# A change to a kernel

A Trainium2 kernel in raw Bass. Each change is traced through the code before it is run; then its result is given, and at the end why.

## The inputs

The reference program's inputs, by name, type and shape:

~~~text
x: float32 [625, 1024]
src: int32 [10625]
dst: int32 [10625]
edge_type_8: int32 [10625]
edge_weight: float32 [10625]
L0_gnn_W: float32 [1024, 1024]
L0_mix_Wq: float32 [1024, 1024]
L0_mix_Wk: float32 [1024, 1024]
L0_mix_Wv: float32 [1024, 1024]
L0_mix_proj: float32 [1024, 256]
L0_ffn_router_w: float32 [1024, 16]
L0_ffn_router_b: float32 [16]
L0_ffn_w_gate: float32 [16, 1024, 1408]
L0_ffn_w_up: float32 [16, 1024, 1408]
L0_ffn_w_down: float32 [16, 1408, 1024]
L0_ffn_sw_gate: float32 [1024, 1408]
L0_ffn_sw_up: float32 [1024, 1408]
L0_ffn_sw_down: float32 [1408, 1024]
L1_gnn_weight: float32 [8, 1024, 1024]
L1_gnn_root: float32 [1024, 1024]
L1_gnn_bias: float32 [1024]
L1_gnn_w_gate: float32 [2048, 1024]
L1_gnn_b_gate: float32 [1024]
L1_mix_Wqkv: float32 [1024, 3072]
L1_mix_bqkv: float32 [3072]
L1_mix_Wout: float32 [1024, 1024]
L1_mix_bout: float32 [1024]
L1_mix_omega: float32 [64, 256]
L1_ffn_w_router: float32 [1024, 8]
L1_ffn_w1: float32 [8, 1024, 64]
L1_ffn_w3: float32 [8, 1024, 64]
L1_ffn_w2: float32 [8, 64, 1024]
L1_ffn_ws1: float32 [1024, 64]
L1_ffn_ws3: float32 [1024, 64]
L1_ffn_ws2: float32 [64, 1024]
~~~

## The kernel

This version passes the check below. Parts that the changes do not touch are left out, as marked.

~~~python
import concourse.bass as bass
from concourse import mybir
ALU = mybir.AluOpType
ACT = mybir.ActivationFunctionType
F32 = mybir.dt.float32
F32R = mybir.dt.float32r
BF16 = mybir.dt.bfloat16
I32 = mybir.dt.int32
U32 = mybir.dt.uint32
U16 = mybir.dt.uint16
I16 = mybir.dt.int16
AX = mybir.AxisListType.X
N, D, T, TP = 625, 1024, 5, 125
# ... lines 14 to 50 left out
    def wait_ge(self, sig, *key):
        v = sig.n if not key else sig.at.get(key[0], 0) if self.counting else sig.at[key[0]]
        if v > self.had.get(sig.name, 0):
            self.e.wait_ge(sig.sem, v)
            self.had[sig.name] = v
# ... lines 56 to 89 left out
    def before(self, key, i=None):
# ... lines 91 to 157 left out
def ts(e, out, x, s1, s2, op0, op1=None):
    return e.tensor_scalar(out, x, s1, s2, op0) if op1 is None else e.tensor_scalar(out, x, s1, s2, op0, op1)
def stt(e, out, x, s, y, op0, op1):
    return e.scalar_tensor_tensor(out=out, in0=x, scalar=s, in1=y, op0=op0, op1=op1)
def lo_of(e, lo, src, hi):
    return e.tensor_tensor(lo, src, hi.bitcast(F32), ALU.subtract)
# ... lines 164 to 169 left out
class Program:
# ... lines 171 to 194 left out
    def memory(self, nc):
# ... lines 196 to 254 left out
        for i, n in enumerate(("s1", "s2")):
# ... lines 256 to 259 left out
        for i, n in enumerate(("s3", "s4")):
# ... lines 261 to 288 left out
        at("xn", R1, 5120)
# ... lines 290 to 404 left out
    def s(self, name):
        if name not in self.sigs:
            self.sigs[name] = Sig(self.nc, name)
        return self.sigs[name]
    def landed(self, name):
        name = "landed_" + RAWS.get(name, name)
        if name not in self.sigs:
            self.sigs[name] = Sig(self.nc, name, 16)
        return self.sigs[name]
    def weights(self):
# ... lines 415 to 433 left out
        def unit(i, region):
# ... lines 435 to 437 left out
            elif kind == "up":
# ... lines 439 to 576 left out
    def sync(self, e):
# ... lines 578 to 585 left out
        for c in self.W.all:
# ... lines 587 to 600 left out
            elif c.region == 1 and c.raw in ("er0", "er1"):
                q.wait_ge(self.s("aggregated"), T - 1)
            elif c.region == 1:
                q.wait_ge(self.s("product"), self.last0)
                q.wait_ge(*self.low(self.last0))
            elif c.region == 2:
                q.wait_ge(*self.low(self.last1))
            elif c.region == 3:
# ... lines 609 to 630 left out
    def a_place(self, q, c):
        if c.over:
            q.wait_ge(self.s("product"), c.over.key)
        elif c.key in (("rw1", 0), ("zgate", 1, 0, 3)):
            q.wait_ge(self.s("x_with"), ("bg", T - 1))
        elif c.key == ("w1", 0):
            q.wait_ge(self.s("summed"), (NW - 1, 1))
        elif c.region == 3:
            q.wait_ge(self.s("product"), ("block", 7, {"ws0": 4, "ws1": 12}[c.slot]))
        elif c.region == 1 and c.slot != "es2":
            q.wait_ge(self.s("x_plus_xn"), T - 1)
            q.wait_ge(self.landed("placed"), 2 * T - 1)
        elif c.region and c.slot:
# ... lines 644 to 688 left out
    def t_nat(self, q, name, h, nk, lhs, ready=None, more=(), slot=None, last=None):
# ... lines 690 to 695 left out
        for i in range((nk + 1) // 2):
# ... lines 697 to 702 left out
            for at, (j, t) in enumerate(steps):
# ... lines 704 to 713 left out
                elif at == len(steps) - 1:
# ... lines 715 to 809 left out
        e, m, S = q.e, self.m, self.s("sorted")
# ... lines 811 to 865 left out
    def v_ends(self, q, name, nb, size, scan):
        e, m, ps, S = q.e, self.m, self.ps, self.s("sorted")
# ... lines 868 to 870 left out
        before, total = ps.one(b, TP, 0, nb), ps.one(b, TP, 64, nb)
# ... lines 872 to 881 left out
        tt(e, nch[:, 1:], end[:, 1:], end[:, 0:nb - 1], ALU.subtract).then_inc(*S.up())
        tt(e, base[:, 1:], base[:, 1:], had[:, 0:nb - 1], ALU.subtract).then_inc(*S.up())
# ... lines 884 to 892 left out
        tt(e, nch, end, nch, ALU.subtract).then_inc(*S.up())
# ... lines 894 to 899 left out
        e, S = q.e, self.s("sorted")
# ... lines 901 to 910 left out
        e, m, S = q.e, self.m, self.s("sorted")
# ... lines 912 to 923 left out
        e, S = q.e, self.s("sorted")
# ... lines 925 to 936 left out
        e, m, S = q.e, self.m, self.s("sorted")
# ... lines 938 to 987 left out
    def layernorm_of(self, L):
        return ([self.m["xn"][0:TP, t * D:(t + 1) * D] for t in range(T)] if L == 1 else
                [self.m[f"lnx{t}"][0:TP, :] for t in range(T)] if L in (0, 2) else [self.m[f"lnt{t}"][0:TP, :] for t in range(T)]), L == 0
    def T_free(self, q, L):
        if L == 1:
            q.wait_ge(self.s("aggregated"), T - 1)
        elif L == 2:
            q.wait_ge(self.s("product"), self.last1)
        elif L == 3:
# ... lines 997 to 1036 left out
    def v_layernorm(self, q, L):
        e, m, ps = q.e, self.m, self.ps
        buf, keep = self.layernorm_of(L)
        S = self.s("deviation")
# ... lines 1041 to 1065 left out
        def norm(t):
# ... lines 1067 to 1069 left out
            ts(e, buf[t], x[:, t, :], m["mv"][0:TP, 2 * t:2 * t + 1], rs[:, t:t + 1], ALU.subtract, ALU.mult).then_inc(*self.s("normalized").up((L, t)))
# ... lines 1071 to 1107 left out
        S = self.s("mix0_sums")
# ... lines 1109 to 1357 left out
    def p_adjacency(self, q):
# ... lines 1359 to 1362 left out
        for c in range(NW):
            if c > 11:
                q.wait_ge(self.s("sources_weighted"), ("low", c - 12))
            elif c > 6:
# ... lines 1367 to 1459 left out
    def v_route(self, q, R, step):
        e, m, ps, S = q.e, self.m, self.ps, self.s("routed")
# ... lines 1462 to 1479 left out
        if step == 2:
# ... lines 1481 to 1486 left out
            tt(e, lg, lg, wide(m5), ALU.subtract).then_inc(*S.up((R, "shifted")))
# ... lines 1488 to 1517 left out
        e, m, S = q.e, self.m, self.s("routed")
# ... lines 1519 to 1529 left out
    def v_places(self, q, step):
        e, m, ps, S = q.e, self.m, self.ps, self.s("routed")
# ... lines 1532 to 1541 left out
        if step == 7:
# ... lines 1543 to 1550 left out
            tt(e, sd, sg, sdp, ALU.subtract).then_inc(*S.up())
# ... lines 1552 to 1563 left out
        for t in {8: (0, 1), 9: (2, 3), 10: (4,)}.get(step, ()):
# ... lines 1565 to 1567 left out
            tt(e, self.x[:, c], self.x[:, c], m["xn"][0:TP, c], ALU.add).then_inc(*self.s("x_plus_xn").up(t))
# ... lines 1569 to 1573 left out
    def t_unit(self, q, i):
# ... lines 1575 to 1577 left out
        elif kind == "up":
# ... lines 1579 to 1584 left out
    def a_unit(self, q, i):
# ... lines 1586 to 1593 left out
        elif kind == "up":
# ... lines 1595 to 1602 left out
    def v_unit(self, q, i):
# ... lines 1604 to 1607 left out
        elif kind == "up":
# ... lines 1609 to 1856 left out
    def p_experts(self, q):
# ... lines 1858 to 1860 left out
        for i in range(2 * T):
            q.wait_ge(self.s("normalized"), (1, i // 2))
            to = bass.IndirectOffsetOnAxis(ap=m["sdi"][0:TP, i:i + 1].bitcast(U32), axis=0)
            e.indirect_dma_start(self.ei[:, :], to, m["xn"][0:TP, (i // 2) * D:(i // 2 + 1) * D], None).then_inc(*self.landed("placed").up(i))
# ... lines 1865 to 1882 left out
    def p_keep(self, q):
        for t in range(T):
            q.wait_ge(self.s("normalized"), (2, t))
            for f, g in shares(TP):
                q.e.dma_start(self.d_xn[f:g, t * D:(t + 1) * D], self.m[f"lnx{t}"][f:g, :]).then_inc(*self.landed("kept_rows").up(t))
# ... lines 1888 to 1930 left out
    def v_rows(self, q, c):
        m = self.m
        q.wait_ge(self.s("rows_high"), c)
        stt(q.e, m[f"gl{c % NR}"], m[f"gr{c % NR}"], m["gw"][:, c:c + 1], m[f"gh{c % NH}"].bitcast(F32), ALU.mult, ALU.subtract).then_inc(*self.s("rows_low").up(c))
# ... lines 1935 to 1946 left out
    def p_rows(self, q):
# ... lines 1948 to 1954 left out
        for c in range(NW):
            if c >= NR:
                q.wait_ge(self.s("summed"), (c - NR, 1))
            elif c > 1:
# ... lines 1959 to 2139 left out
    def a_z(self, q, nm, p):
# ... lines 2141 to 2150 left out
        else:
            q.wait_ge(self.landed("kept_rows"), T - 1)
            q.wait_ge(self.s("x_with"), "bout")
# ... lines 2154 to 2257 left out
    def v_attention(self, q):
# ... lines 2259 to 2263 left out
        q.wait_ge(self.landed("kept_rows"), T - 1)
        q.wait_ge(self.s("x_with"), "bout")
# ... lines 2266 to 2301 left out
    def part(self, kh, t):
        return lambda k: self.Tt(4 * kh + k, t)
# ... lines 2304 to 2306 left out
    def jobs(self, n):
        two_of = lambda g, lhs, start, tag=None: [(g, i, lhs(i), start, tag) for i in range(2)]
        return {"B11": two_of("Y", lambda i: self.part(0, i), True) + [("V", 0, self.part(0, 4), True, None)],
                "T1": two_of("Z", lambda i: self.mixed("s1", i), True),
                "T2": two_of("Y", lambda i: self.mixed("s2", i), False, "p1"),
                "B21": two_of("X", lambda i: self.part(1, i), True) + [("V", 0, self.part(1, 4), False, None)],
                "T3": two_of("Y", lambda i: self.mixed("s3", i), False, "u2") + [("V", 1, self.part(0, 4), True, None)],
                "B22": two_of("Z", lambda i: self.mixed("s4", i), False, "c22") + [("V", 1, self.mixed("s5", 0, TP), False, None)],
# ... lines 2315 to 2321 left out
    def t_blocks(self, q, r):
# ... lines 2323 to 2326 left out
        for s, (n, j) in enumerate(STEPS):
# ... lines 2328 to 2339 left out
            for x, k in steps:
                g, i, lhs, start, tag = jobs[x]
                if j == k == 0:
# ... lines 2343 to 2345 left out
                    elif tag:
# ... lines 2347 to 2352 left out
                elif last:
# ... lines 2354 to 2364 left out
    def a_relations(self, q):
# ... lines 2366 to 2375 left out
        for r in range(1, 8):
            for s in range(NSTEP):
                if s + 2 < NSTEP:
                    self.a_block_high(q, r, s + 2)
                elif r < 7:
                    self.a_block_high(q, r + 1, s + 2 - NSTEP)
                elif s == NSTEP - 2:
# ... lines 2383 to 2385 left out
                self.a_block_leaves(q, r, s)
    def a_mixed(self, q, n):
        q.wait_ge(self.s("mixed"), n)
        q.e.activation(self.m[f"s{n}_h"], self.m[f"s{n}"], ACT.Copy).then_inc(*self.s("high").up(("mixed", n)))
    def v_mixed(self, q, n):
        q.wait_ge(self.s("high"), ("mixed", n))
        if n < 3:
            q.wait_ge(self.s("mixed"), 2 * n)
        lo_of(q.e, self.m[f"s{n}_l"], self.m[f"s{n}"], self.m[f"s{n}_h"]).then_inc(*self.s("low").up(("mixed", n)))
    def a_block_high(self, q, r, s):
        n, j = STEPS[s]
        hi, src, _ = self.block(r, s)
        if n[0] == "B":
            q.wait_ge(self.landed(f"{n}_{j}"), r)
        else:
            q.wait_ge(self.s("block_mixed"), (r, n, j))
        over = self.before_block(r, s, 3)
        if over:
            q.wait_ge(self.s("product"), over)
        else:
            q.wait_ge(*((self.s("x_with"), ("xn", T - 1)), (self.s("x_with"), "bout"), (self.s("counted"), 0))[s])
        q.e.activation(hi, src, ACT.Copy).then_inc(*self.s("high").up(("block", r, s)))
    def v_block_low(self, q, r, s):
        hi, src, lo = self.block(r, s)
        q.wait_ge(self.s("high"), ("block", r, s))
        lo_of(q.e, lo, src, hi).then_inc(*self.s("low").up(("block", r, s)))
    def v_block_mixed(self, q, r, n, j):
        m = self.m
        x, y, op = {"T1": ("B12", "B11", ALU.subtract), "T2": ("B22", "T1", ALU.subtract), "T3": ("B12", "B22", ALU.subtract),
                    "T4": ("B21", "T2", ALU.subtract)}[n]
        if r > 1:
            q.wait_ge(self.s("product"), ("block", r - 1, STEPS.index((n, j))))
        elif n in ("T1", "T2") and (n, j) != ("T1", 0):
            q.wait_ge(self.s("product"), ("rel", 0, 1, {("T1", 1): 2, ("T2", 0): 2, ("T2", 1): 3}[n, j]))
        elif (n, j) == ("T4", 0):
            q.wait_ge(self.s("product"), ("rel", 0, 1, 3))
        for z in (x, y):
            if z[0] == "B":
                q.wait_ge(self.landed(f"{z}_{j}"), r)
            else:
                q.wait_ge(self.s("block_mixed"), (r, z, j))
        if n == "T3":
            q.wait_ge(self.s("block_mixed"), (r, "T1", j))
        tt(q.e, m[f"{n}_{j}"], m[f"{x}_{j}"], m[f"{y}_{j}"], op).then_inc(*self.s("block_mixed").up((r, n, j)))
    def y_at(self, h, t):
        return self.m["y"][0:TP, t * D + h * 512:t * D + (h + 1) * 512]
    def a_leave(self, q, h, t):
        q.wait_ge(self.s("product"), ("rel", 0, h, "t", t))
        q.e.activation(self.y_at(h, t), self.ps.one(self.ps.group["rel", 0, h][t], TP), ACT.Copy).then_inc(*self.ps.out(("rel", 0, h), t))
    def a_block_leaves(self, q, r, s):
        ps = self.ps
        copies = {1: ("Y", "p1", [(0, 0), (0, 1)]), 5: ("Y", "u2", [(1, 0), (1, 1)]), 8: ("Y", "u3", [(1, 2), (1, 3)]),
                  9: ("V", None, [(0, 4)]), 11: ("V", None, [(1, 4)]), 13: ("Y", "c21", [(0, 2), (0, 3)])}
        if s not in copies:
            return
        g, tag, places = copies[s]
        for x, (h, t) in enumerate(places):
            i = x if g == "Y" else h
            q.wait_ge(self.s("product"), ("block", r, s, x if g == "Y" else 2))
            q.wait_ge(self.landed(f"y_{t}"), r - 1)
            q.e.activation(self.y_at(h, t), ps.one(ps.group[g, r][i], TP), ACT.Copy).then_inc(*ps.out((g, r), i, tag))
    def v_block_leaves(self, q, r, s):
        ps = self.ps
        sums = {8: ("Z", "c22", "u3", 3, [(1, 2), (1, 3)]), 9: ("X", None, "p1", 9, [(0, 0), (0, 1)]), 11: ("Z", "c12", "u2", 11, [(1, 0), (1, 1)])}
        if s not in sums:
            return
        g, tag, had, step, places = sums[s]
        for i, (h, t) in enumerate(places):
            q.wait_ge(self.s("product"), ("block", r, step, i))
            q.wait_ge(*ps.done(("Y", r), i, had))
            y = self.y_at(h, t)
            tt(q.e, y, ps.one(ps.group[g, r][i], TP), y, ALU.add).then_inc(*ps.out((g, r), i, tag))
    def v_relations(self, q):
        for h in range(2):
            for i in range(4):
                self.v_low(q, ("rel", 0, h, i))
                if h == 0:
                    self.v_edges(q, i)
                    if i > 1:
                        self.v_add(q, 2 * (i - 2))
# ... lines 2466 to 2490 stand in the diff
        self.v_block_mixed(q, 1, "T1", 1)
        self.v_block_low(q, 1, 1)
        self.v_mixed(q, 2)
        for j in range(2):
            self.v_block_mixed(q, 1, "T2", j)
        for r in range(1, 8):
            for s in range(NSTEP):
                if s + 2 < NSTEP:
                    self.v_block_low(q, r, s + 2)
                elif r < 7:
                    self.v_block_low(q, r + 1, s + 2 - NSTEP)
                elif s == NSTEP - 2:
                    self.v_low(q, ("qkv", 8), 1)
                self.v_block_leaves(q, r, s)
                if s < 2:
                    self.v_block_mixed(q, r, "T4", s)
                if s == 0:
                    for j in range(2):
                        self.v_block_mixed(q, r, "T3", j)
                if r == 1 and s in (1, 3, 4):
                    self.v_mixed(q, {1: 3, 3: 4, 4: 5}[s])
                if r == 1 and s > 4 and s % 2:
                    self.v_counts(q, (s - 5) // 2)
                if s > 9 and r < 7:
                    self.v_block_mixed(q, r + 1, *(("T1", 0), ("T1", 1), ("T2", 0), ("T2", 1))[s - 10])
        self.v_weights(q)
        q.e.memset(self.m["sd"][:, 0:1], 1.0).then_inc(*self.s("row_weights").up())
        q.e.tensor_scalar(self.m["gtl"], self.m["gtl"], -1.0, None, ALU.mult).then_inc(*self.s("row_weights").up(1))
    def v_edges(self, q, step):
        e, m = q.e, self.m
        seb = m["seb"].rearrange("p (c f) -> p c f", f=4)
        S = self.s("edge_columns")
        if step == 0:
            q.wait_ge(self.landed("edges_again"), 0)
            ts(e, m["gidx"], seb[:, :, 0], 0.0, None, ALU.max).then_inc(*S.up())
            ts(e, m["gdst"], seb[:, :, 2], 0.0, None, ALU.max).then_inc(*S.up("indices"))
            e.tensor_copy(m["gtl"], seb[:, :, 1]).then_inc(*S.up("targets"))
            tt(e, m["ohr"].rearrange("p (c r) -> p c r", r=8), self.iota[:, 0:8].unsqueeze(1).to_broadcast([128, NW, 8]),
               seb[:, :, 3].unsqueeze(2).to_broadcast([128, NW, 8]), ALU.is_equal).then_inc(*S.up("relations"))
            q.wait_ge(S, "targets")
        n = NCB // 2
        a = step % 2 * n
        tt(e, m[f"csel{step // 2}"].rearrange("p (c n) -> p c n", c=NCB)[:, a:a + n, :], self.iota[:, 0:128].unsqueeze(1).to_broadcast([128, n, 128]),
           m["gtl"][:, step * n:(step + 1) * n].unsqueeze(2).to_broadcast([128, n, 128]), ALU.is_equal).then_inc(*self.s("count_targets").up(step))
    def v_counted(self, q):
        ps = self.ps
        q.wait_ge(self.s("counted"), 0)
        for i in range(2):
            q.e.tensor_copy(self.m["cs"][0:TP, i * NCB * 8:(i + 1) * NCB * 8], ps.one(ps.group["cnt"][i], TP, 0, NCB * 8)).then_inc(*ps.out("cnt", i))
    def v_counts(self, q, t):
        e, m, ps = q.e, self.m, self.ps
        S = self.s("counts")
        cs, ct, inv = m["cs"][0:TP, :], m["ct"][0:TP, :], m["inv"][0:TP, :]
        for i in range(2):
            q.wait_ge(*ps.done("cnt", i))
        by = lambda z: z.rearrange("p (g k) -> p g k", g=NG)
        q.wait_ge(S)
        stt(e, by(ct), m["gblk"][0:TP, :].unsqueeze(2).to_broadcast([TP, NG, GC * 8]), float(t), by(cs), ALU.is_equal, ALU.mult).then_inc(*S.up())
        q.wait_ge(S)
        e.tensor_reduce(inv[:, t * 8:(t + 1) * 8], ct.rearrange("p (c r) -> p r c", r=8), AX, ALU.add).then_inc(*S.up())
        if t == T - 1:
            q.wait_ge(S)
            ts(e, inv, inv, 1.0, None, ALU.max).then_inc(*S.up())
            q.wait_ge(S)
            e.reciprocal(inv, inv).then_inc(*S.up("inv"))
    def v_weights(self, q):
        e, m = q.e, self.m
        by = lambda n: m[n].rearrange("p (c r) -> p c r", r=8)
        q.wait_ge(self.landed("row_weights"), NW - 1)
        tt(e, by("wrow"), by("wrow"), by("ohr"), ALU.mult).then_inc(*self.s("row_weights").up())
        q.wait_ge(self.s("row_weights"))
        e.tensor_reduce(m["gw"], by("wrow"), AX, ALU.add).then_inc(*self.s("row_weights").up(0))
    def p_relations(self, q):
        e, m = q.e, self.m
        q.wait_ge(self.landed("edges"), EC - 1)
# ... lines 2566 to 2571 stand in the diff
        for c in range(NW):
            g = 28 + 2 * c // 3
# ... lines 2574 to 2591 stand in the diff
            q.wait_ge(*self.ps.done(("ln", 2, T - 1), kh, "low"))
        tt(q.e, z, h0, h1, ALU.add).then_inc(*S.up())
        for i, x in enumerate((l0, l1)):
            q.wait_ge(S)
            tt(q.e, z, z, x, ALU.add).then_inc(*S.up(*([5] if i else [])))
    def v_add(self, q, n):
        t = n // 2
        x = rows(self.x, T)[:, t, :]
        if n % 2:
            q.wait_ge(self.landed("row"), "bout")
            q.wait_ge(self.s("x_with"), ("xn", t))
            tt(q.e, x, x, self.m["row"][0:TP, :], ALU.add).then_inc(*self.s("x_with").up(*(["bout"] if t == T - 1 else [])))
        else:
            tt(q.e, x, x, self.m[f"lnx{t}"][0:TP, :], ALU.add).then_inc(*self.s("x_with").up(("xn", t)))
    def a_window(self, q):
        ahead = 2
        for b, key, slot in self.blocks():
            for i in range(10):
                if i == 1:
                    self.a_high(q, key)
                if b == 0 and i > 1:
                    self.a_part(q, i - 2)
                c = self.summed_at.get(slot + i)
                if c == 0:
                    for j in range(ahead):
                        self.a_rows(q, j)
                if c is not None and c + ahead < NW:
                    self.a_rows(q, c + ahead)
                if b >= 18 and i == 9:
                    for t in self.blocks_of_u(b - 16):
                        self.a_turned_u(q, t)
    def v_window(self, q):
        ps = self.ps
        ahead = 2
        self.ud = self.landed("bias_of_u"), 0
        for b, key, slot in self.blocks():
            for i in range(10):
                c = self.summed_at.get(slot + i)
                if i == 2:
                    self.v_low(q, key)
                if b == 0 and i > 1:
                    self.v_part(q, i - 2)
                if c == 0:
                    for j in range(ahead):
                        self.v_rows(q, j)
                if c is not None and c % GC == GC - 1:
                    self.v_sum(q, c // GC)
                if c is not None and c + ahead < NW:
                    self.v_rows(q, c + ahead)
                if b in (3, 7) and i % 2:
                    self.v_root(q, b // 4, i // 2)
                if b in (11, 15) and i % 2:
                    q.wait_ge(self.s("x_with"), "bout")
                    self.v_add_x1(q, ("Wout", (b - 11) // 4), (b - 11) // 4, i // 2)
                if b >= 18 and i == 9:
                    for t in self.blocks_of_u(b - 16):
                        self.v_turned_u(q, t)
            if b == 15:
                self.xd = ps.done(("Wout", 1), T - 1)
    def v_root(self, q, h, t):
        u = self.m["ua"][0:TP, t * D + h * 512:t * D + (h + 1) * 512]
        q.wait_ge(self.s("product"), ("root", h, "t", t))
        q.wait_ge(*self.ud)
        tt(q.e, u, self.ps.one(self.ps.group["root", h][t], TP), u, ALU.add).then_inc(*self.ps.out(("root", h), t))
        self.ud = self.ps.done(("root", h), t)
    def t_gate(self, q):
        ps = self.ps
        for h in range(2):
            group = ("z", h)
            if not h:
                ps.held, ps.next = set(range(8)) - set(self.slot_banks), self.slot_banks[0]
            bs = ps.take(group, T)
            ps.held = set(bs)
            for part in (1, 0):
                for i in range(4):
                    if h and not part and i > 1:
                        if i == 2:
                            self.t_gate_end(q, bs)
                        continue
                    key = ("zgate", h, part, i)
                    hi, lo = self.t_chunk(q, key)
                    first, last = part == 1 and i == 0, part == 0 and i == 3
                    for at, (j, t) in enumerate([(j, t) for j in range(2) for t in range(T)] if not last else [(j, t) for t in range(T) for j in range(2)]):
# ... lines 2675 to 2685 left out
                        elif not last and at == 2 * T - 1:
# ... lines 2687 to 2726 left out
    def v_turned_u(self, q, t):
# ... lines 2728 to 2739 left out
        tt(e, u, u, m["xnk"][0:TP, t * D:(t + 1) * D], ALU.subtract).then_inc(*self.s("tanh_less_x").up(t))
# ... lines 2741 to 2748 left out
    def v_gate(self, q):
        e, m, ps = q.e, self.m, self.ps
        for h in range(2):
# ... lines 2752 to 2756 left out
            for t in range(T):
# ... lines 2758 to 2763 left out
                q.wait_ge(self.s("x_with"), ("bg", t))
# ... lines 2765 to 2772 left out
    def p_gate(self, q):
# ... lines 2774 to 2776 left out
        for t in range(T):
            q.wait_ge(self.s("tanh_less_x"), t)
            if t:
                q.wait_ge(self.s("x_with"), ("bg", t - 1))
            tt(e, tb, m["ua"][0:TP, t * D:(t + 1) * D], m["row"][0:TP, :], ALU.mult).then_inc(*self.s("bias_times").up(t))
            q.wait_ge(self.s("bias_times"), t)
            q.wait_ge(self.s("x_with"))
            tt(e, rows(self.x, T)[:, t, :], rows(self.x, T)[:, t, :], tb, ALU.add).then_inc(*self.s("x_with").up(("bg", t)))
# ... lines 2785 to 2886 left out
        e, m, S = q.e, self.m, self.s("routed")
# ... lines 2888 to 2956 left out
~~~

## The check

Each version is built for the chip and then run in the instruction-level simulator with its race detector on. The run must end, and the outputs must be finite and agree with the reference within bounds. A version can fail by a data race, a semaphore race, a deadlock, NaN or inf, wrong values, a read of memory that it has not written, or a refusal by the build. The simulator fills memory that was never written with NaN and refuses most reads of bytes that still belong to an earlier tile.

## Change 1, to the kernel above

~~~diff
--- before.py
+++ after.py
@@ -2466,25 +2466,13 @@
                 elif i == 0:
                     for t in range(2, T):
                         self.v_add(q, 2 * t)
-                    self.v_halves(q, "s2", 0, 0)
-                    self.v_halves(q, "s1", 0, 2)
-                elif i == 1:
-                    q.wait_ge(self.landed("kept_rows"), T - 1)
-                    q.wait_ge(self.s("x_with"), ("xn", T - 1))
-                    self.v_halves(q, "s4", 1, 2)
-                    self.v_mix(q, "s3", "s1", "s2", ALU.subtract)
-                    self.v_mix(q, "s1", "s1", "s4", ALU.add)
-                    self.v_mix(q, "s2", "s1", "s2", ALU.subtract)
                 elif i == 2:
                     self.v_counted(q)
-                    self.v_halves(q, "s4", 1, 0)
-                    self.v_mix(q, "s4", "s4", "s2", ALU.subtract)
                     for t in range(3):
                         self.v_add(q, 2 * t + 1)
                 else:
                     for t in range(3, T):
                         self.v_add(q, 2 * t + 1)
-                    self.v_last(q)
         self.v_block_mixed(q, 1, "T1", 0)
         self.v_mixed(q, 1)
         self.v_block_low(q, 1, 0)
@@ -2566,6 +2554,17 @@
         e.dma_start(m["seb"], self.d_edges.rearrange("(p c) f -> p (c f)", p=128)).then_inc(*self.landed("edges_again").up(0))
         for f, g in shares(TP):
             e.dma_start(m["row"][f:g, :], self.a["brow"][1, f:g, :]).then_inc(*self.landed("row").up("bout"))
+        self.p_halves(q, "s2", 0, 0)
+        self.p_halves(q, "s1", 0, 2)
+        q.wait_ge(self.landed("kept_rows"), T - 1)
+        q.wait_ge(self.s("x_with"), ("xn", T - 1))
+        self.p_halves(q, "s4", 1, 2)
+        self.p_mix(q, "s3", "s1", "s2", ALU.subtract)
+        self.p_mix(q, "s1", "s1", "s4", ALU.add)
+        self.p_mix(q, "s2", "s1", "s2", ALU.subtract)
+        self.p_halves(q, "s4", 1, 0)
+        self.p_mix(q, "s4", "s4", "s2", ALU.subtract)
+        self.p_last(q)
         q.wait_ge(self.s("counts"), "inv")
         e.dma_start(self.d_inv.rearrange("(t p) r -> p t r", p=TP), m["inv"][0:TP, :].rearrange("p (t r) -> p t r", r=8)).then_inc(*self.landed("inverses").up(0))
         q.wait_ge(self.landed("inverses"), 0)
@@ -2574,18 +2573,18 @@
             q.wait_ge(self.s("low"), ("block", g // NSTEP + 1, g % NSTEP))
             of = bass.IndirectOffsetOnAxis(ap=m["gdst"][:, c:c + 1].bitcast(U32), axis=0)
             e.indirect_dma_start(m["wrow"][:, c * 8:(c + 1) * 8], None, self.d_inv[:, :], of).then_inc(*self.landed("row_weights").up(c))
-    def v_halves(self, q, n, kh, t):
+    def p_halves(self, q, n, kh, t):
         S = self.s("mixed")
         h, l = (self.m["T_" + j].rearrange("p (k n) -> p k n", k=KD)[:, 4 * kh:4 * kh + 4, t * TP:(t + 2) * TP].bitcast(F32) for j in "hl")
         for u in range(t, t + 2):
             q.wait_ge(*self.ps.done(("ln", 2, u), kh, "low"))
         q.wait_ge(S)
         tt(q.e, self.m[n].rearrange("p (k n) -> p k n", k=4), h, l, ALU.add).then_inc(*S.up())
-    def v_mix(self, q, n, x, y, op):
+    def p_mix(self, q, n, x, y, op):
         S = self.s("mixed")
         q.wait_ge(S)
         tt(q.e, self.m[n], self.m[x], self.m[y], op).then_inc(*S.up(int(n[1])))
-    def v_last(self, q):
+    def p_last(self, q):
         S, z = self.s("mixed"), self.m["s5"].rearrange("p (k n) -> p k n", k=4)
         (h0, l0), (h1, l1) = ([self.m["T_" + j].rearrange("p (k n) -> p k n", k=KD)[:, 4 * kh:4 * kh + 4, 4 * TP:N].bitcast(F32) for j in "hl"] for kh in range(2))
         for kh in range(2):
~~~

### Trace

1. The diff, hunk by hunk.
 - Hunk 1, in `v_relations`: removes the Vector calls building `s2`, `s1`, `s4`, `s3` and `s5`, the waits on `landed("kept_rows")` and `x_with ("xn", T - 1)`, and the whole branch header `elif i == 1:`. The headers `elif i == 0:`, `elif i == 2:` and `else:` stay.
 - Hunk 2, in `p_relations`: the same calls, in the same order, on GpSimd, after the `row` DMAs and before the wait for `counts "inv"`.
 - Hunk 3: `v_halves`, `v_mix` and `v_last` become `p_halves`, `p_mix` and `p_last`; bodies unchanged. They touch `T_h`, `T_l`, `s1` to `s5` and the semaphore `mixed`.

2. Operand legality. The moved instructions are `tensor_tensor` adds and subtracts between SBUF tensors: `m["T_h"]`, `m["T_l"]` and `m[n]`. None is PSUM; `ps.done` supplies only a wait. GpSimd can run elementwise work on SBUF. Each partition is read and written by the core that owns it. Legal.

3. Semaphore `mixed`. The printed increments all sit in the three moved functions, so one engine still makes them all, in one order: keys 3, 1, 2, 4, 5. `a_mixed` waits for key n. `v_mixed(1)` waits for key 2, since the `s2` mix reads `s1`; `v_mixed(2)` waits for key 4, since the `s4` mix reads `s2`. These already protect the readers across engines. Each `p_halves` and each `p_mix` has `q.wait_ge(S)` right before its instruction, so both the in-place `s1 + s4` and the second writing of `s4` wait for their predecessors.

4. Can GpSimd and Vector block each other? GpSimd now waits for `kept_rows`, which `p_keep` signals on the same queue. If `p_keep` stood behind `p_relations`, the old kernel would already have cycled: GpSimd waits for `counts "inv"`, whose Vector producer stood behind Vector's wait for `kept_rows`. So `p_keep` comes first. The wait for `("xn", 4)` is met by `v_add(8)` at h = 1, i = 0. Before that Vector needs `edges_again`, whose DMA GpSimd issues ahead of the new block. The `row` DMA is also ahead of it. `v_mixed(1)` on Vector waits for GpSimd, and GpSimd needs `inv` only after all its mixes. No cycle in the printed lines.

5. Memory freed for `s1` to `s5`. `s4` keeps both explicit waits, and `s3` follows them in the same queue. The addresses of `s1`, `s2` and `s5`, and what previously used them, are in lines left out. The same holds for `T1_0`, which Vector now writes without having waited for `kept_rows`. These could be races but are not decidable here.

6. The branch structure left by hunk 1. The printed chain is:
 - `if h == 0:` with `v_edges` and, for i > 1, `v_add(q, 2 * (i - 2))`;
 - `elif i == 0:` with `v_add(q, 2 * t)` for t = 2, 3, 4;
 - `elif i == 2:` with `v_counted` and `v_add(q, 2 * t + 1)` for t = 0, 1, 2;
 - `else:` with `v_add(q, 2 * t + 1)` for t = 3, 4.
 
 Where does h = 1, i = 1 go? Its branch is gone and neither test matches, so it falls into `else:`.

7. The loop by hand.
 - h = 0, i = 2, 3: `v_add(0)`, `v_add(2)`, adding `lnx0` and `lnx1`.
 - h = 1, i = 0: `v_add(4)`, `(6)`, `(8)`.
 - h = 1, i = 1: now `v_add(7)`, `v_add(9)`, adding `row` to x[3] and x[4].
 - h = 1, i = 2: `v_add(1)`, `(3)`, `(5)`.
 - h = 1, i = 3: `v_add(7)`, `v_add(9)` again.
 
 Formerly there were ten adds, each n from 0 to 9 once. Now there are twelve, and x[3] and x[4] receive the output bias twice. `x_with` rises by two more, and key `"bout"` is issued twice.

8. Could the repeat be harmless? `tt(q.e, x, x, self.m["row"][0:TP, :], ALU.add)` works in place and is not idempotent. Rows 375 to 624 of x end up one `bout` too large wherever the bias is not zero. Both executions work on real data: `landed("row"), "bout"` and `("xn", t)` are waited for. So the values are finite but wrong.

9. Ordering of the repeated add. The second `v_add(7)` reads and writes x[3], last written by the first `v_add(7)`. Its waits are `landed("row")` and `x_with ("xn", 3)`. The latter value was reached by `v_add(6)`, before the first `v_add(7)`. `wait_ge` emits nothing when `v > self.had.get(...)` is false, so both waits vanish the second time. With e as the `x_with` count after `v_add(8)`, the i = 1 adds raise it to e+1 and e+2, while Vector's highest printed request here is e. The same holds for `v_add(9)` on x[4].

10. Does anything between them order the pair? At i = 2 the odd adds wait for older keys. `v_counted` waits for `counted`, whose printed Vector inputs are the h = 0 `count_targets`. `v_low` for i = 2 and 3 waits through lines left out, and nothing printed makes them depend on the i = 1 adds. The Trainium skill's VectorE page says its DRAIN does not make a same-engine read-after-write safe. It also says one intervening Vector operation removed the stale read in measurement, so the chip might give the doubled sum here. That is not a semaphore ordering, though. The kernel itself waits in such a case: `v_edges` waits for `"targets"` although the `ohr` instruction intervenes. A race detector that wants a semaphore between writer and reader finds none here.

11. Weighing. The moved arithmetic is legal, its counts agree and no cycle appears. The fault is the lost `elif i == 1:`, which runs `v_add(7)` and `v_add(9)` twice on every schedule. Two consequences follow: an unordered in-place update of x[3] and x[4], reportable during the run, and a doubled bias, visible only when outputs are compared. The first is met earlier, so the forecast is a data race. Wrong values come second, if the detector accepts the order of Vector's own queue.

Verdict before the run: it fails with a data race (chance of passing: 3 in 100).

### Result

The version failed with a data race.

~~~text
RaceCondition: Single-core race (core 0)
READ(x_55) without proper synchronization with prior op WRITE(x_55) which is DVE instruction #1199, but this READ is only synchronized with DVE instructions through #1197.
Prior Instruction I-22153 : DVE TensorTensor wait:S[x_with]>=4 out=[dt.float32@x_55_set+3072:[[5120, 125], [1, 1024]]] in=[dt.float32@x_55_set+3072:[[5120, 125], [1, 1024]], dt.float32@row_321_set:[[1024, 125], [1, 1024]]] op=AluOpType.add  update:S[x_with]++1
Current Instruction I-22164 : DVE TensorTensor out=[dt.float32@x_55_set+3072:[[5120, 125], [1, 1024]]] in=[dt.float32@x_55_set+3072:[[5120, 125], [1, 1024]], dt.float32@row_321_set:[[1024, 125], [1, 1024]]] op=AluOpType.add  update:S[x_with]++1
~~~

## Trying a fix

Step 6 found it; steps 9 and 10 give the race. I-22153 (DVE #1199) and I-22164 (synchronized only through #1197) are both `v_add(7)`: offset 3072 is x[3]. The deleted `elif i == 1:` caused this. A repair must keep i = 1 out of `else:`; its former waits can be the body.

~~~diff
--- before.py
+++ after.py
@@ -2467,4 +2467,7 @@
                     for t in range(2, T):
                         self.v_add(q, 2 * t)
+                elif i == 1:
+                    q.wait_ge(self.landed("kept_rows"), T - 1)
+                    q.wait_ge(self.s("x_with"), ("xn", T - 1))
                 elif i == 2:
                     self.v_counted(q)
@@ -2555,8 +2558,8 @@
         for f, g in shares(TP):
             e.dma_start(m["row"][f:g, :], self.a["brow"][1, f:g, :]).then_inc(*self.landed("row").up("bout"))
+        q.wait_ge(self.landed("kept_rows"), T - 1)
+        q.wait_ge(self.s("x_with"), ("xn", T - 1))
         self.p_halves(q, "s2", 0, 0)
         self.p_halves(q, "s1", 0, 2)
-        q.wait_ge(self.landed("kept_rows"), T - 1)
-        q.wait_ge(self.s("x_with"), ("xn", T - 1))
         self.p_halves(q, "s4", 1, 2)
         self.p_mix(q, "s3", "s1", "s2", ALU.subtract)
~~~

Each of the ten adds runs once again, so the race and doubled bias go. Vector again waits for `kept_rows` before writing `T1_0`. GpSimd now waits for `("xn", T - 1)` before writing `s2` and `s1`. Vector reaches that count without any mix, so no cycle arises. The remaining risk is the left-out addresses of `s4` and `s5`, whose earlier users may have been ordered only by Vector's later position; still, passing is somewhat likelier. Chance of passing: 60 in 100.

The patched version passed the check.

The pass confirms that the new `elif i == 1:` closes the race. The patch cures the fault but adds order that the message does not ask for. It restores Vector's two waits and puts GpSimd's `s2` and `s1` adds behind both waits. That need was guessed from left-out addresses. The patched version was not run on a chip.

## Why change 1 failed

The rule behind the message: a Vector instruction that reads and writes x in place needs a wait or an explicit drain covering the earlier Vector write of the same bytes. Before the change, the branch for i = 1 kept that index out of `else:`, so each add ran once. In the printed lines `v_add(7)` then followed only `v_add(6)` on x[3], and its wait for `("xn", 3)` covers that write. The repeat had no wait because `if v > self.had.get(sig.name, 0):` drops a count already asked for. Emitted, it would not have helped: the count 4 is reached by `v_add(6)`, before the first `v_add(7)`, so it does not cover that write.

The VectorE page of the Trainium skill agrees that DRAIN does not make a same-engine read-after-write safe, but reports that one intervening operation removed the measured staleness. The failing version would give a chip wrong values anyway wherever the bias is nonzero, because the code adds it twice to x[3] and x[4] (not run).

The trace in hindsight. The forecast of a data race was right. Steps 6, 7 and 9 decided it and hold: the fall-through, twelve adds against ten, and repeated waits that emit nothing. Step 9's e is 5. Step 10 rested partly on `v_low`, whose lines are left out; the message settles that nothing there covered the write. Step 5 left the memory of `s1`, `s2`, `s5` and `T1_0` open. The patched version passes with Vector's waits restored and GpSimd's moved forward, so it shows that this order suffices in the simulator, not that each wait is needed. It also bears out step 4's finding of no cycle. The second fault named, the doubled bias, is absent from the patched version.

To carry over. When a block is moved out of an if/elif chain that ends in `else`, run every loop index through the remaining tests. If an index now repeats an in-place add, the result is wrong wherever the added value is nonzero. Check also whether any wait of the second add covers the first one's write; a wait for a count reached before the first add does not, whether it is emitted or dropped.
